# A change to a kernel

A Trainium2 kernel in raw Bass. Each change is traced through the code before it is run; then its result is given, and at the end why.

## The inputs

The reference program's inputs, by name, type and shape:

~~~text
L0_attn_x: float32 [4, 1024, 128]
L0_attn_qkv_w: float32 [384, 128]
L0_attn_temperature: float32 [16, 1, 1]
L0_attn_proj_w: float32 [128, 128]
L0_attn_proj_b: float32 [128]
L0_ffn_weight_q: int8 [128, 128]
L0_ffn_weight_scale: float32 [128]
L0_ffn_bias: float32 [128]
L1_attn_Wq: float32 [128, 128]
L1_attn_Wk: float32 [128, 128]
L1_attn_Wv: float32 [128, 128]
L1_attn_q_gamma: float32 [8]
L1_attn_q_beta: float32 [8]
L1_attn_k_gamma: float32 [8]
L1_attn_k_beta: float32 [8]
L1_attn_Wo: float32 [128, 128]
L1_attn_bo: float32 [128]
L1_ffn_w_gate: int32 [384, 128]
L1_ffn_w_up: int32 [384, 128]
L1_ffn_w_down: int32 [128, 384]
~~~

## The kernel

This version passes the check below. Parts that the changes do not touch are left out, as marked.

~~~python
from contextlib import ExitStack
import numpy as np
import concourse.bass as bass
from concourse import mybir
ALU = mybir.AluOpType
ACT = mybir.ActivationFunctionType
AX = mybir.AxisListType
F32 = mybir.dt.float32
F32R = mybir.dt.float32r
BF16 = mybir.dt.bfloat16
I32 = mybir.dt.int32
I8 = mybir.dt.int8
P = 128
B, S, C = 4, 1024, 128
H, D = 16, 8
GH = 4
GB = H // GH
HR = P // GH
SR = HR // 2
HALF = 512
NH2 = S // HALF
KT = S // P
TC = HALF // P
# ... lines 24 to 26 left out
PARTS = 2
PRODUCTS = PARTS * PARTS
SLOTS = 3
PS = 8
KB = 4
VB = 4
BK = HALF // 32
ACC, SIDE = 6, 7
# ... lines 35 to 38 left out
BOUND = 60.0
# ... lines 40 to 44 left out
NP = len(PASSES)
# ... lines 46 to 69 left out
STEPS = []
# ... lines 71 to 73 left out
NS = len(STEPS)
HOLDS = [[s for s in range(NS) if p_ in [x[0] for x in STEPS[s][1]]] for p_ in range(NP)]
FIRST, LAST_STEP = [x[0] for x in HOLDS], [x[-1] for x in HOLDS]
STEPS = [(*x, FIRST[x[0]] == s, LAST_STEP[x[0]] == s) for s, x in enumerate(STEPS)]
# ... lines 78 to 103 left out
FIRST_KEYS = [("prep", 1, "pe", "qkT", 1), ("prep", 1, "dve", "scale_q", 0), ("prep", 1, "pe", "qkT", 0)]
def lanes():
# ... lines 106 to 109 left out
        if PASSES[p][3] == GB - 1 and p < NP - 1:
            turns += [(None, p, "dve", "yT", p), (None, p, "pe", "proj", p)]
    return {"p": FIRST_KEYS + [u for c in range(2, NCH) for u in unit("prep", c)],
            "m": [u for c in range(NCH) for u in unit("mid", c)] + unit("last", NCH - 2),
# ... lines 114 to 120 stand in the diff
tm - m p m < <m < <mmmpm < mp <m mp <m mp m tm <t t <mm
<mp <m <mmp mm - <pmm pp |mm <mm mm |m |pm tm - <m - m <p mm <mm
m p <m p < <mmpm p m |t <tm t | <mm mtp | <mp <mm < mt m
tt <m <llm mlmm <mm <mmm |l |ml m pm ppm m <mm <l t <lm <lmm <lm p |lm
lm l < mm < l <m l <l <pl <llt <p t <tll <mmp mm mp <l <mp mm
p m m |t <mm <mmp mm m < pmp mp pm mp <m <m <mmp ttm m tm <m
# ... lines 127 to 143 left out
    assert all(next(x, None) is None for x in left.values())
# ... lines 145 to 148 left out
    for name, c, e, what, k in [x for items in SIDE_ORDER for x in items]:
# ... lines 150 to 153 left out
FILL = number_fills()
def slot_of(name, c, what, k):
    for s, items in enumerate(SIDE_ORDER):
        for x in items:
            if (x[0], x[1], x[3], x[4]) == (name, c, what, k):
                return s
    assert (name, c) in (("prep", 0), ("prep", 1), ("last", NCH - 1)), (name, c, what, k)
    return -1 if name == "prep" else NS + 1
def check_order():
    for p, (layer, b, qh, g) in enumerate(PASSES):
        job = ("prep", "mid")[layer]
# ... lines 165 to 172 left out
class Chain:
    def __init__(self, eng, sem):
        self.eng, self.sem, self.n = eng, sem, 0
    def step(self, ins):
        self.n += 1
        ins.then_inc(self.sem, 1)
        return self.n
    def need(self):
        self.eng.wait_ge(self.sem, self.n)
    def link(self, ins):
        self.step(ins)
        self.need()
def bc(ap, shape):
    return ap.to_broadcast(shape)
def rsqrt_first(v, ch, y, x, t):
    ch.link(v.tensor_scalar(y.bitcast(I32), x.bitcast(I32), -0.5, float(RSQRT_SEED), ALU.mult, ALU.add))
    ch.link(v.scalar_tensor_tensor(out=t, in0=y, scalar=-RSQRT_STEP, in1=y, op0=ALU.mult, op1=ALU.mult))
    ch.link(v.tensor_tensor(t, t, x, ALU.mult))
    ch.link(v.scalar_tensor_tensor(out=y, in0=t, scalar=RSQRT_STEP * 2.38924456, in1=y, op0=ALU.add, op1=ALU.mult))
def rsqrt_second(v, ch, y, x, t):
    root = 0.375 ** 0.5
    ch.link(v.scalar_tensor_tensor(out=t, in0=y, scalar=root, in1=y, op0=ALU.mult, op1=ALU.mult))
    ch.link(v.tensor_tensor(t, t, x, ALU.mult))
    ch.link(v.scalar_tensor_tensor(out=t, in0=t, scalar=-1.25 / root, in1=t, op0=ALU.add, op1=ALU.mult))
    ch.link(v.scalar_tensor_tensor(out=y, in0=t, scalar=1.875, in1=y, op0=ALU.add, op1=ALU.mult))
def program(nc, a, ctx):
    sb = lambda n, s, d: ctx.enter_context(nc.sbuf_tensor(n, s, d))
    sem = lambda n: ctx.enter_context(nc.semaphore(n))
    parts_dram = nc.dram_tensor("parts_scratch", (2, 2, B, GB * P, S), F32, kind="Internal").ap()
# ... lines 202 to 210 stand in the diff
    w_hid = sb("w_hid", [P, 2, HID], F32R)
    w_down = sb("w_down", [P, HID], F32)
    vecs = sb("vecs", [P, 4, C], F32)
    small = sb("small", [P, H + 4 * D], F32)
    temp = small[:, 0:H]
    gb = small[:, H:H + 4 * D].rearrange("p (n u d) -> p n u d", n=2, u=2)
    rope = sb("rope", [P, KT, 2, D], F32)
    rot = sb("rot", [P, 3, KT, 2, D], F32)
    ident = sb("ident", [P, P], F32)
    ident_b = sb("ident_b", [P, P], BF16)
    q_st = sb("q_st", [P, KB, HALF], F32R)
    k_st = sb("k_st", [P, KB, S], F32R)
# ... lines 223 to 228 left out
    far = sb("far", [P, 2], I32)
# ... lines 230 to 236 left out
    xT = sb("xT", [P, 2, HALF], F32)
    th_end = [xT[:, n, :] for n in range(2)]
    warm = sb("warm", [P, HALF], BF16)
    job = {}
    for name in ("prep", "mid"):
        job[name] = {
            "qkv": sb(f"{name}_qkv", [P, TC, 3 * C], F32),
            "qk": sb(f"{name}_qk", [P, TC, 2 * C], F32), "st": sb(f"{name}_st", [P, 3, TC * 32], F32),
            "part": sb(f"{name}_part", [P, 2, PARTS, HALF], F32R),
        }
    tok = {}
    for name in ("mid", "last"):
        y12 = sb(f"{name}_y12", [P, 2, TC, C], F32)
        tok[name] = {
            "st": sb(f"{name}_tok", [P, 7, 2 * TC], F32), "bn": sb(f"{name}_bn", [P, TC, 6], F32),
# ... lines 252 to 257 stand in the diff
    yTp = sb("yTp", [P, PARTS, HALF], F32R)
    cst = sb("cst", [P, 3, 2 * H], F32)
    yo = sb("yo", [P, TC, C], F32)
    xq = sb("xq", [P, TC, C], BF16)
    xqT = sb("xqT", [P, HALF], BF16)
    hT = sb("hT", [P, NJ, HALF], F32)
    w_hid_i = hT[:].bitcast(I32).rearrange("p j s -> p (j s)")[:, 0:3 * HID].rearrange("p (n c) -> p n c", n=3)
    th = sb("th", [P, 2, HALF], F32)
# ... lines 266 to 278 stand in the diff
    v_in, more_v_in = sem("v_in"), sem("more_v_in")
    scores_ready = sem("scores_ready")
    probs_ready = sem("probs_ready")
    masked = sem("masked")
    sums_ready = sem("sums_ready")
    sums_turned = sem("sums_turned")
# ... lines 285 to 291 stand in the diff
    end_shift, end_norm_act, out_act = sem("end_shift"), sem("end_norm_act"), sem("out_act")
    named = lambda what: {n: sem(f"{n}_{what}") for n in job}
    qkv_copied = sem("qkv_copied")
    v_stored = named("v_stored")
    qk_ready = named("qk_ready")
    parts_ready = sem("parts_ready")
    parts_out = {n: [sem(f"{n}_{x}_out") for x in ("q", "k")] for n in job}
    second_k_out = sem("second_k_out")
    own = {n: sem(f"{n}_own") for n in ("prep", "mid", "last", "turn")}
    xq_ready = sem("xq_ready")
    bias_added = sem("bias_added")
    attn_ready, norm_ready = sem("attn_ready"), {n: sem(f"{n}_norm") for n in tok}
    tanh_ready, out_ready, y_out = sem("tanh_ready"), sem("out_ready"), sem("y_out")
    row_scores, row_read, shift_made = sem("row_scores"), sem("row_read"), sem("shift_made")
# ... lines 306 to 312 stand in the diff
    PAIR = 2 * P
    pair = lambda h: slice(h * PAIR, (h + 1) * PAIR)
    tiles = lambda h: slice(2 * h, 2 * h + 2)
    TURN_BANK, DOWN_BANK = (4, 5), (ACC, SIDE, 0, 1)
    HOLD = (5, 18, 2, 2, 6)
    th_of = lambda j: th[:, 0, :] if j == 0 else th_end[j - 1]
    tiles_of = lambda c: slice((c % NH2) * TC, (c % NH2 + 1) * TC)
    def chunks_needed(layer, b, qh):
        return b * NH2 + (NH2 if layer == 0 else qh + 1)
    def first_rows(eng, p, u, dst, y):
        part = job["prep"]["part"][p * HR:(p + 1) * HR, u, y % PARTS if u else y // PARTS, :]
        eng.dma_start(dst[y:P:PRODUCTS, p, 0:HALF].bitcast(F32), part.bitcast(F32)).then_inc(rows_in[p], 16)
    def parts_sent(eng, name, u, n):
        pools = (name, u) == ("prep", 1) and n > 1
        eng.wait_ge(parts_out[name][u], 16 * PARTS * (n - pools))
        if pools:
            eng.wait_ge(second_k_out, 16 * PARTS)
    def wait_copied(eng, name, c):
        if (name, c) in (("prep", 0), ("prep", 1)):
            eng.wait_ge(qkv_copied, c + 1)
        else:
            eng.wait_ge(side_read, FILL[name, c, "qkv", TC - 1] + 1)
    def send_parts(eng, name, c, u):
        if (name, c) == ("prep", 0):
            eng.wait_ge(parts_ready, 2 - u)
        else:
            eng.wait_ge(side_read, FILL[name, c, "qkT", u] + 1)
        view = parts_dram[layer_job.index(name), u, c // NH2].rearrange("(r y) s -> r y s", y=PRODUCTS)
        for p in range(PARTS):
            y = slice(p, PRODUCTS, PARTS) if u else slice(p * PARTS, (p + 1) * PARTS)
            eng.dma_start(view[:, y, (c % NH2) * HALF:(c % NH2 + 1) * HALF],
                         bc(buffers(name, c)["part"][:, u, p, :].bitcast(F32).unsqueeze(1), [P, PARTS, HALF])
                         ).then_inc(second_k_out if (name, c, u) == ("prep", 1, 1) else parts_out[name][u], 16)
    block = ctx.enter_context(nc.Block())
    @block.sync
    def _(sp):
        def load_x(c):
            if c >= 2:
                wait_copied(sp, "prep", c - 2)
            sp.dma_start(xT[:, c % 2, :], a["xT"][:, c * HALF:(c + 1) * HALF]).then_inc(x_in[c % 2], 16)
        def rows(p, u, dst, cols, done):
            layer, b, qh, g = PASSES[p]
            sp.dma_start(dst.bitcast(F32), parts_dram[layer, u, b, g * P:(g + 1) * P, cols]).then_inc(done, 16)
        def load_rows(p):
# ... lines 357 to 359 left out
            if p >= KB:
                sp.wait_ge(scores_ready, 2 * (LAST_STEP[p - KB] + 1))
# ... lines 362 to 366 left out
        def store_out(c):
            if c == NCH - 1:
                for h in range(2):
                    sp.wait_ge(*((out_act, 1) if h else (out_ready, c + 1)))
                    sp.dma_start(a["out"][c * HALF + h * PAIR:c * HALF + (h + 1) * PAIR, :].rearrange("(t p) c -> p t c", p=P),
                                 yo[:, tiles(h), :]).then_inc(y_out, 16)
                return
# ... lines 374 to 379 stand in the diff
                         (w_ffn8[:], a["w0_ffn"]), (w_hid_i[:, 0, :], a["w_gate"]),
                         (w_hid_i[:, 1, :], a["w_up"]),
                         (w_hid_i[:, 2, :].rearrange("p (j c) -> p j c", j=NJ),
                          a["w_down"].rearrange("(j p) c -> p j c", p=P)),
                         (vecs[:].rearrange("p n c -> p (n c)"), a["vecs"].partition_broadcast(P)),
                         (rope[:].rearrange("p t a d -> p t (a d)"), a["rope"].rearrange("(t p) a -> p t a", p=P))):
            sp.dma_start(dst, src).then_inc(late_in, 16)
# ... lines 387 to 395 stand in the diff
        far_scores = sp.value_load(far_any[0:1, 0:1], min_val=0, max_val=1)
        sp.wait_ge(side_read, FILL["prep", 1, "qkT", 1] + 1)
        for y in range(PRODUCTS):
            sp.dma_start(k_st[y:P:PRODUCTS, 0, HALF:S].bitcast(F32),
                         job["mid"]["part"][0:P // PRODUCTS, 1, y % PARTS, :].bitcast(F32)).then_inc(more_rows_in, 16)
# ... lines 401 to 405 left out
        def shift_rows(p):
            sp.wait_ge(shift_copied, p + 1)
            sp.dma_start(shift_dram.rearrange("r (t q) -> (r t) q", q=P), shiftT[:]).then_inc(shift_out, 16)
            sp.wait_ge(shift_out, p * 16 + 16)
            for h in range(GH):
                sp.dma_start(shift_st[h * HR:h * HR + PARTS, p % 2, :].bitcast(F32),
                             shift_dram[h * PARTS:(h + 1) * PARTS, :]).then_inc(shift_in, 16)
        todo = [(first_slot(p), 0, "shifts", p, None) for p in range(NP)]
# ... lines 414 to 426 left out
        todo.sort(key=lambda x: x[:2])
# ... lines 428 to 452 left out
    def _(pool):
# ... lines 454 to 475 left out
        def add_bias(p):
            layer, b, qh, g = PASSES[p]
            c = b * NH2 + qh
            if p == GB - 1:
                pool.wait_ge(late_in, 16 * NLATE)
                pool.wait_ge(x_first_in, 16)
            elif p == 2 * GB - 1:
                pool.wait_ge(x_rest_in, 16 * (NCH - 1))
            if layer:
                pool.wait_ge(side_filled, FILL["mid", c, "normT", 0] + 1)
            g_.tensor_tensor(x_all[:, c, :, :], x_all[:, c, :, :], bc(vecs[:, 3 * layer, :].unsqueeze(1), [P, TC, C]),
                             ALU.add).then_inc(bias_added, 1)
        def mask(s):
# ... lines 489 to 496 left out
        pool.wait_ge(qkv_copied, 1)
        pool.sem_inc(v_stored["prep"], 1)
        pool.wait_ge(pool_consts, 4)
        copy_v(0, slice(0, TC)).then_inc(v_in, 1)
        store_v("prep", 1)
        pool.wait_ge(v_stored["prep"], 2)
        copy_v(0, slice(TC, KT)).then_inc(more_v_in, 1)
        g_.memset(v_st[:, 1:VB], 0.0).then_inc(pool_consts, 1)
        g_.memset(future[:], 0.0).then_inc(pool_consts, 1)
        pool.wait_ge(pool_consts, 6)
        g_.memset(v_st[:, 1:VB:2, :, :, SR + D:SR + D + 1], 1.0).then_inc(pool_consts, 1)
        g_.memset(v_st[:, 2, :, :, D:D + 1], 1.0).then_inc(pool_consts, 1)
        g_.affine_select(out=future[:], in_=future[:], compare_op=ALU.is_ge, fill=-1e38, base=0,
                         pattern=[[-1, P]], channel_multiplier=1).then_inc(pool_consts, 1)
        g_.tensor_copy(ident_b[:], ident[:]).then_inc(pool_consts, 1)
        send_parts(pool, "prep", 1, 1)
        pool.wait_ge(pool_consts, 10)
        g_.memset(shift_parts[:].bitcast(F32), 0.0).then_inc(pool_consts, 1)
        g_.memset(ones_st[:].bitcast(F32), 1.0).then_inc(pool_consts, 1)
        todo = [(s + 1, 0, "mask", s) for s in range(NS) if STEPS[s][3]]
        for p in range(1, NP):
            layer, b, qh, g = PASSES[p]
            got = [slot_of(layer_job[layer], c, "qkv", TC - 1) for c in range(chunks_needed(layer, b, qh))]
            todo.append((max([LAST_STEP[p - VB] + 3 if p >= VB else 0] + [s + 1 for s in got]), 2, "load", p))
        for name in job:
            for c in range(2 if name == "prep" else 0, NCH):
                todo.append((slot_of(name, c, "qkv", TC - 1) + 1, 1, name, c))
        todo += [(FIRST[p - 1], 3, "bias", p) for p in range(GB - 1, NP, GB)]
        todo.sort(key=lambda x: x[:2])
        for _, _, what, n in todo:
            if what == "bias":
                add_bias(n)
            elif what == "mask":
                mask(n)
            elif what == "load":
                load_v(n)
            else:
                store_v(what, n)
    @block.scalar
    def _(act):
        def tanh(c, j):
# ... lines 538 to 569 stand in the diff
            for pr in range(2):
                k = 2 * s + pr
                act.wait_ge(scores_ready, k + 1)
                nc.scalar.activation(probs[:, k % PS, :, 0:w], slot(k)[:, :, 0:w], ACT.Exp).then_inc(probs_ready, 1)
# ... lines 574 to 584 left out
        for t in range(2, TC):
            scaled(t, tok["last"]["y1"][:, t, :], ps[:, t, 0:P]).then_inc(end_norm_act, 1)
        for h in range(2):
            act.wait_ge(end_turned, h + 1)
            nc.scalar.activation(yTp[:, 0, pair(h)], ps[:, TURN_BANK[h], 0:PAIR], ACT.Copy).then_inc(end_high, 1)
        for j in range(NJ):
            act.wait_ge(end_filled, 2 * j + 1)
            nc.scalar.activation(th_of(j), ps[:, 2 * j, :], ACT.Tanh, scale=0.5 / 127).then_inc(tanh_ready, 1)
# ... lines 593 to 598 left out
    def _(pe):
        mm, tp = nc.tensor.matmul, nc.tensor.transpose
        def turn4(src, dst, idn):
            for t in range(TC):
                last_ = tp(dst[:, t * P:(t + 1) * P], src(t), idn[:])
            return last_
# ... lines 605 to 607 left out
        def quarters(dst, src, w, first=True, last=True):
            for n in range(P // HR):
                row = slice(n * HR, (n + 1) * HR)
                last_ = mm(dst[row, :], src[:, row], w, start=first, stop=last)
            return last_
        def down(k):
            for j in range(NJ):
                last_ = quarters(side[:, k * P:(k + 1) * P], hT[:, j, k * P:(k + 1) * P], w_down[:, j * P:(j + 1) * P],
                                 j == 0, j == NJ - 1)
            return last_
        def end():
# ... lines 619 to 629 left out
            for t in range(TC):
                pe.wait_ge(*((end_norm, t + 1) if t < 2 else (end_norm_act, t - 1)))
                last_ = tp(ps[:, TURN_BANK[t // 2], t % 2 * P:(t % 2 + 1) * P], tok["last"]["y1"][:, t, :], ident[:])
                if t % 2:
                    last_.then_inc(end_turned, 1)
            hold(HOLD[2], 0)
            part = lambda u, j, n: mm(ps[:, 2 * j + u, :], w_hid[:, u, j * P:(j + 1) * P], yTp[:, n, :],
# ... lines 637 to 641 left out
            for u in range(2):
                part(u, 0, 1).then_inc(end_filled, 1)
            for j in range(1, NJ):
                for u in range(2):
                    part(u, j, 0)
                    part(u, j, 1).then_inc(end_filled, 1)
# ... lines 648 to 650 left out
            for j in range(NJ):
                pe.wait_ge(h_ready, j + 1)
                for t in range(TC):
                    if j == 0 and t >= 2:
                        residual(t)
                    last_ = mm(ps[:, DOWN_BANK[t], 0:P], hT[:, j, t * P:(t + 1) * P],
                               w_down[:, j * P:(j + 1) * P], start=False, stop=(j == NJ - 1))
                    if j == NJ - 1:
                        last_.then_inc(end_down, 1)
                for _ in range(HOLD[3 + j] if j < NJ - 1 else 0):
# ... lines 661 to 668 stand in the diff
                    pe.wait_ge(late_consts, 1)
                pe.wait_ge(attn_ready, k // GB + 1)
                for t in range(TC):
                    last_ = quarters(side[:, t * P:(t + 1) * P], attn[:, t * P:(t + 1) * P], w_out[:, layer, :])
            elif what == "normT":
                pe.wait_ge(norm_ready[lane(name, c)], norm_number(name, c))
                last_ = turn4(lambda t: x_all[:, c, t, :] if name == "mid" else tok[lane(name, c)]["y1"][:, t, :], side, ident)
            elif what == "xqT":
                pe.wait_ge(xq_ready, c + 1)
                last_ = turn4(lambda t: xq[:, t, :], side_b, ident_b)
            elif what == "ffn":
                for t in range(TC):
                    last_ = mm(side[:, t * P:(t + 1) * P], xqT[:, t * P:(t + 1) * P], w_ffn[:], start=True, stop=True)
            elif what == "qkv":
                src = xT[:, c % 2] if name == "prep" else yT
                if name == "prep" and k == 0:
                    pe.wait_ge(x_in[c % 2], c // 2 * 16 + 16)
                last_ = quarters(side[:, 0:3 * C], src[:, k * P:(k + 1) * P], w_qkv[0 if name == "prep" else 1])
            elif what == "qkT":
                pe.wait_ge(qk_ready[name], 2 * c + 2 - k)
                last_ = turn4(lambda t: buffers(name, c)["qk"][:, t, k * C:(k + 1) * C], side, ident)
            elif what in ("gate", "up"):
                for n in range(PARTS):
                    last_ = mm(side, w_hid[:, 0 if what == "gate" else 1, k * P:(k + 1) * P], yTp[:, n, :],
                               start=(n == 0), stop=(n == PARTS - 1))
            elif what == "down":
                last_ = down(k)
            last_.then_inc(side_filled, 1)
        def scores(k, shifted):
# ... lines 698 to 704 stand in the diff
                pe.wait_ge(more_rows_in, 16 * PRODUCTS)
            if k % 2 == 0 and tiles_[0][0:2] == (1, TC):
                pe.wait_ge(second_rows_in, 16)
            if k >= SLOTS:
                pe.wait_ge(probs_ready, k - SLOTS + 1)
            for p, kt, lo, at, n in tiles_:
                for e in range(2):
                    h = k % 2 * 2 + e
                    row = slice(h * HR, (h + 1) * HR)
                    last_ = mm(slot(k)[:, e, at:at + n], k_st[row, p % KB, kt * P:(kt + 1) * P],
                               q_st[row, p % KB, lo:HALF], start=True, stop=not shifted)
                    if shifted:
                        row = slice(h * HR, h * HR + PARTS)
                        last_ = mm(slot(k)[:, e, at:at + n], ones_st[row, :], shift_st[row, p % 2, lo:HALF], start=False, stop=True)
            last_.then_inc(scores_ready, 1)
        def sums(s):
# ... lines 721 to 732 left out
            for x, (p, kt, lo, at, n) in enumerate(tiles_):
                for h in range(GH):
                    last_ = mm(acc[HR * h:HR * (h + 1), lo:HALF], v_st[:, p % VB, kt, h, :],
                               probs[:, (2 * s + h // 2) % PS, h % 2, at:at + n], start=FIRST[p] == s and p % 2 == 0 and x == 0,
                               stop=LAST_STEP[p] == s and p % 2 == 1 and x == len(tiles_) - 1, skip_group_check=True)
            last_.then_inc(sums_ready, 1)
        def shifts(p):
# ... lines 740 to 743 left out
            if p == 0:
                pe.wait_ge(more_rows_in, 16 * PRODUCTS)
# ... lines 746 to 749 left out
            for r in range(NR):
# ... lines 751 to 755 left out
                for kh in range(-(-keys // HALF)):
                    w = min(HALF, keys - kh * HALF)
                    last_ = mm(ps[:, 2 * (r % 2) + kh, 0:w], q_st[row, p % KB, t * P:(t + 1) * P],
                               k_st[row, p % KB, kh * HALF:kh * HALF + w], start=True, stop=True)
                last_.then_inc(row_scores, 1)
            pe.wait_ge(shift_made, p + 1)
            tp(ps[:, 4, 0:P], shift_parts[:].bitcast(F32).rearrange("p z h a t -> p (z h a t)"), ident[:]).then_inc(shiftT_ps, 1)
            pe.wait_ge(shift_in, 64 * (p + 1))
        def keep_warm(n, bank):
# ... lines 765 to 811 stand in the diff
            end()
        with pe.If(far_scores < 1):
            steps(False)
# ... lines 815 to 817 left out
    def _(dve):
        v = nc.vector
        tt, ts, stt = v.tensor_tensor, v.tensor_scalar, v.scalar_tensor_tensor
        chain = {n: Chain(dve, own[n]) for n in own}
        cc = Chain(dve, sem("consts_own"))
        shift_chain = Chain(dve, shift_own)
        def first_consts():
# ... lines 825 to 843 stand in the diff
            ch.link(ts(far[:, 1:2], m[:, 1:2], BOUND, None, ALU.is_gt))
            ch.link(tt(far_any[:], far[:, 0:1], far[:, 1:2], ALU.max))
            dve.sem_inc(flags_made, 1)
        def later_consts(what, k):
            ch = cc
            full, half = [P, KT, 2, D], [P, KT, 2, D // 2]
            by_pos = lambda n, j: gb[:, n, :, j].unsqueeze(1)
# ... lines 851 to 856 left out
            elif what == "centre":
                heads = w_qkv[1][:, 0:2 * C].rearrange("p (h d) -> p h d", d=D)
                mean = cst[:, 2, :]
# ... lines 860 to 876 left out
        def layernorm(name, what, src, dst, done=None):
            ch, s_, bn = chain[name], tok[name]["st"], tok[name]["bn"]
# ... lines 879 to 882 left out
            elif what == "ln_aggr":
# ... lines 884 to 886 left out
                mv = s_[:, 0, :].rearrange("p (t a) -> p t a", a=2)
# ... lines 888 to 898 left out
        def rows_norm(name, c, what):
            j, ch = buffers(name, c), chain[name]
            qk, sq, out, s_ = j["qkv"][:, :, 0:2 * C], j["sq"], j["qk"], j["st"]
            if (name, c) == ("prep", 0):
                qk = ps[:, 0:TC, 0:2 * C]
            n = TC * (2 if name == "prep" else 2 * H)
            if name == "prep":
                by = lambda x: x.rearrange("p t (u c) -> p t u c", c=C)
                per = lambda k: s_[:, k, 0:n].rearrange("p (t u) -> p t u", u=2)
                wide = [P, TC, 2, C]
            else:
                by = lambda x: x.rearrange("p t (h d) -> p t h d", d=D)
                per = lambda k: s_[:, k, 0:n].rearrange("p (t h) -> p t h", t=TC)
                wide = [P, TC, 2 * H, D]
# ... lines 913 to 1035 left out
        def read(name, c, what, k):
            fill = FILL[name, c, what, k]
# ... lines 1038 to 1045 left out
            elif what == "normT" and name == "last":
                ch = chain[lane(name, c)]
                ch.link(v.tensor_copy(yTp[:, 0, :], side))
                tt(yTp[:, 1, :], side, yTp[:, 0, :].bitcast(F32), ALU.subtract).then_inc(side_read, 1)
            elif what == "normT":
                v.tensor_copy(yT[:], side).then_inc(side_read, 1)
            elif what == "xqT":
                v.tensor_copy(xqT[:], side_b).then_inc(side_read, 1)
            elif what == "ffn":
                ch, y2, xs = chain[name], tok[name]["y2"], tok[name]["st"][:, 5, 0:TC]
                for t in range(TC):
                    op = stt(out=y2[:, t, :], in0=side_t[:, t, :], scalar=xs[:, t:t + 1], in1=vecs[:, 1, :],
                             op0=ALU.mult, op1=ALU.mult)
                    op.then_inc(side_read, 1) if t == TC - 1 else ch.step(op)
                ch.need()
                got()
            elif what == "qkv":
# ... lines 1063 to 1066 left out
                v.tensor_copy(job[name]["qkv"][:, k, :], side[:, 0:3 * C]).then_inc(side_read, 1)
                if k == TC - 1:
                    got()
            elif what == "qkT":
                part, ch = buffers(name, c)["part"], chain[name]
                if k == 1 and c and (name, c) != ("prep", 1):
                    for u in range(2):
                        parts_sent(dve, name, u, c)
                if k == 1 and (name, c) == ("mid", 0):
                    for u in range(2):
# ... lines 1077 to 1083 stand in the diff
                    stt(out=part[:, 0, 1, :], in0=side, scalar=tcol, in1=part[:, 0, 0, :].bitcast(F32), op0=ALU.mult,
                        op1=ALU.subtract).then_inc(side_read, 1)
                else:
                    ch.link(v.tensor_copy(part[:, k, 0, :], side))
                    tt(part[:, k, 1, :], side, part[:, k, 0, :].bitcast(F32), ALU.subtract).then_inc(side_read, 1)
            elif what == "gate":
                v.tensor_copy(gate_sb[:, k % 2, :], side).then_inc(side_read, 1)
            elif what == "up":
                dve.wait_ge(tanh_ready, c * NJ + (k + 1))
                chain[lane(name, c)].link(stt(out=th[:, k % 2, :], in0=th[:, k % 2, :], scalar=1.0, in1=gate_sb[:, k % 2, :], op0=ALU.add, op1=ALU.mult))
                stt(out=hT[:, k, :], in0=side, scalar=0.5 / 127 ** 3, in1=th[:, k % 2, :], op0=ALU.mult,
                    op1=ALU.mult).then_inc(side_read, 1)
            elif what == "down":
                b = tok[lane(name, c)]
                tt(b["y2"][:, k, :], side_t[:, k, :], b["y1"][:, k, :], ALU.add).then_inc(side_read, 1)
                if k == TC - 1:
                    got()
        def shifts(p):
# ... lines 1102 to 1117 left out
            tt(shift_parts[:, 0, :, 1, :], m, shift_parts[:, 0, :, 0, :].bitcast(F32),
               ALU.subtract).then_inc(shift_made, 1)
            dve.wait_ge(shiftT_ps, p + 1)
            ch.link(v.tensor_copy(shiftT[:], ps[0:GH * PARTS * TC, 4, 0:P]))
            dve.sem_inc(shift_copied, 1)
# ... lines 1123 to 1147 stand in the diff
            for s in range(NS + 1):
                if shifted:
                    for p in range(NP):
                        if first_slot(p) == s:
                            shifts(p)
                units([x for x in SIDE_ORDER[s] if x not in FIRST_KEYS])
# ... lines 1154 to 1158 left out
        for n, ch in chain.items():
# ... lines 1160 to 1163 left out
def rope_table():
    pos = np.arange(S, dtype=np.float32)[:, None]
    di = np.arange(0, D, 2, dtype=np.float32) / np.float32(D)
    theta = pos * np.exp(-di * np.float32(np.log(10000.0)), dtype=np.float32)
    cos = np.repeat(np.cos(theta), 2, axis=1)
# ... lines 1169 to 1174 stand in the diff
    import concourse.bacc as bacc
    from concourse.bass_utils import run_bass_kernel_spmd as run
    g = {k: np.asarray(v) for k, v in inputs.items()}
# ... lines 1178 to 1184 stand in the diff
        "w_gate": g["L1_ffn_w_gate"].T, "w_up": g["L1_ffn_w_up"].T, "w_down": g["L1_ffn_w_down"].T,
        "vecs": np.concatenate([g["L0_attn_proj_b"], g["L0_ffn_weight_scale"], g["L0_ffn_bias"], g["L1_attn_bo"]]),
        "small": np.concatenate([g["L0_attn_temperature"].reshape(H), g["L1_attn_q_gamma"], g["L1_attn_k_gamma"],
                                 g["L1_attn_q_beta"], g["L1_attn_k_beta"]]),
        "rope": rope_table(),
    }
    arrays = {k: np.ascontiguousarray(v) for k, v in arrays.items()}
# ... lines 1192 to 1199 left out
~~~

## The check

Each version is built for the chip and then run in the instruction-level simulator with its race detector on. The run must end, and the outputs must be finite and agree with the reference within bounds. A version can fail by a data race, a semaphore race, a deadlock, NaN or inf, wrong values, a read of memory that it has not written, or a refusal by the build. The simulator fills memory that was never written with NaN and refuses most reads of bytes that still belong to an earlier tile.

## Change 1, to the kernel above

~~~diff
--- before.py
+++ after.py
@@ -114,7 +114,7 @@
             "l": [u for c in range(NCH - 2) for u in unit("last", c)],
             "c": unit("consts", 0), "t": turns}
 ORDER = """
-p p p - - - - <pc c <cp < p - <pp - pp |tc < <p pp
+- - - - - p p p <pcc <cp < p - <pp - pp |tc < <p pp
 < <p < <p - <p - <p < pp <p <p |ttp |p |tm mmmm < <pmm m p
 - <m < |mmm <mm m | |mmm tm - m - <m - <m mm <mpmm < <mm pm
 < <mp < <m t <tm t <mm <mpmm <m mm |p mmp mm <m |mm - |m |mpm p
@@ -202,9 +202,10 @@
     shift_dram = nc.dram_tensor("shift_scratch", (GH * PARTS, HALF), F32, kind="Internal").ap()
     x_all = sb("x_all", [P, NCH, TC, C], F32)
     v_all = sb("v_all", [P, 2, 2, KT, C], F32)
-    w_cols = sb("w_cols", [P, 6 * C + 4], F32)
-    w_qkv = [w_cols[:, 0:3 * C], w_cols[:, 3 * C + 4:6 * C + 4]]
-    tcol = w_cols[:, 3 * C:3 * C + 1]
+    w_cols = sb("w_cols", [P, 6 * C + 8], F32)
+    w_qkv = [w_cols[:, 0:3 * C], w_cols[:, 3 * C + 8:6 * C + 8]]
+    tcol, first_tcol = w_cols[:, 3 * C:3 * C + 1], w_cols[:, 3 * C + 1:3 * C + 2]
+    low_q, sign_q, low_k, sign_k = [w_cols[:, 3 * C + n:3 * C + n + 1] for n in range(2, 6)]
     w_out = sb("w_out", [P, 2, C], F32)
     w_ffn8 = sb("w_ffn8", [P, C // 4], I32)
     w_ffn = sb("w_ffn", [P, C], BF16)
@@ -252,6 +253,9 @@
             "y1": y12[:, 0], "y2": y12[:, 1], "both": y12,
         }
     job["prep"]["sq"] = job["prep"]["qk"]
+    first_qk = job["prep"]["qkv"][:].rearrange("p t c -> p (t c)")[:, 0:TC * 2 * HR * PRODUCTS].rearrange(
+        "p (t u f y) -> p t u f y", t=TC, u=2, y=PRODUCTS)
+    first_sign = job["mid"]["part"][:, 0, :, :]
     job["mid"]["sq"] = tok["mid"]["both"][:].rearrange("p a t c -> p (a t c)").rearrange("p (t c) -> p t c", t=TC)
     yT = sb("yT", [P, HALF], F32)
     squares = attn[:, 0:C]
@@ -266,13 +270,13 @@
     gate_sb = sb("gate_sb", [P, 2, HALF], F32)
     ps = ctx.enter_context(nc.psum_tensor("ps", [P, 8, HALF], F32))
     acc, side = ps[:, ACC, :], ps[:, SIDE, :]
-    head_bank = {1: ps[:, TC, :], 0: ps[:, TC + 1, :]}
+    FIRST_BANK, V_BANK = (5, 4), 5
     side_b = side.bitcast(BF16)[:, 0:HALF]
     def slot(k):
         q = k % SLOTS
         return ps[:, 2 * q:2 * q + 2, :]
     w_in, small_in, late_in = sem("w_in"), sem("small_in"), sem("late_in")
-    x_first_in, x_rest_in, head_copied = sem("x_first_in"), sem("x_rest_in"), sem("head_copied")
+    x_first_in, x_rest_in = sem("x_first_in"), sem("x_rest_in")
     pool_consts, flags_made, late_consts = sem("pool_consts"), sem("flags_made"), sem("late_consts")
     rows_in = [sem(f"rows_in{n}") for n in range(KB)]
     more_rows_in, second_rows_in = sem("more_rows_in"), sem("second_rows_in")
@@ -285,7 +289,8 @@
     side_filled, side_read = sem("side_filled"), sem("side_read")
     x_in = [sem(f"x_in{n}") for n in range(2)]
     warm_ready, head_qkv, norms_ready = sem("warm_ready"), sem("head_qkv"), sem("norms_ready")
-    tcol_made, head_high = sem("tcol_made"), sem("head_high")
+    tcol_made, first_scaled, first_turned = sem("tcol_made"), sem("first_scaled"), sem("first_turned")
+    first_signed, first_made = sem("first_signed"), sem("first_made")
     head_turned, end_filled, h_ready, end_down = sem("head_turned"), sem("end_filled"), sem("h_ready"), sem("end_down")
     end_attn, end_proj, end_norm, end_turned = sem("end_attn"), sem("end_proj"), sem("end_norm"), sem("end_turned")
     end_high, end_low = sem("end_high"), sem("end_low")
@@ -306,7 +311,8 @@
     shiftT_ps, shift_copied, shift_own = sem("shiftT_ps"), sem("shift_copied"), sem("shift_own")
     shift_out, shift_in = sem("shift_out"), sem("shift_in")
     POOL_CONSTS = 11
-    WARM = (10, 4, 0, 22, 7)
+    HEAD_SQUARES = 2
+    WARM = (8, 7)
     NLATE = 9
     layer_job = ("prep", "mid")
     buffers = lambda name, c: job["mid" if (name, c) == ("prep", 1) else name]
@@ -374,6 +380,8 @@
             sp.wait_ge(out_ready, c + 1)
             sp.dma_start(a["out"][c * HALF:(c + 1) * HALF, :].rearrange("(t p) c -> p t c", p=P), yo[:]).then_inc(y_out, 16)
         load_x(0)
+        sp.wait_ge(w_in, 16)
+        sp.wait_ge(x_in[0], 16)
         load_x(1)
         for dst, src in ((w_qkv[1], a["w1_qkv"]),
                          (w_out[:, 0, :], a["w0_proj"]), (w_out[:, 1, :], a["w1_out"]),
@@ -387,9 +395,6 @@
         load_x(2)
         for u, dst in ((1, k_st), (0, q_st)):
             sp.wait_ge(parts_ready, 2 - u)
-            for y in range(PRODUCTS // 2):
-                first_rows(sp, 0, u, dst, y)
-        for u, dst in ((1, k_st), (0, q_st)):
             for y in range(PRODUCTS):
                 first_rows(sp, 1, u, dst, y)
         sp.wait_ge(flags_made, 1)
@@ -538,32 +543,30 @@
             act.wait_ge(side_read, FILL["last", c, "gate", j] + 1)
             nc.scalar.activation(th[:, j % 2, :], gate_sb[:, j % 2, :], ACT.Tanh, scale=0.5 / 127).then_inc(tanh_ready, 1)
         def head():
-            act.dma_start(w_cols[:, 0:3 * C + 1], a["w0_qkv"]).then_inc(w_in, 16)
+            act.dma_start(w_cols[:, 0:3 * C + 6], a["w0_qkv"]).then_inc(w_in, 16)
             act.dma_start(small[:], a["small"].partition_broadcast(P)).then_inc(small_in, 16)
-            def square(c, t):
-                for u in range(2):
-                    done = 2 * (c * TC + t) + u
-                    if done:
-                        act.wait_ge(norms_ready, done)
-                    nc.scalar.activation(squares, ps[:, c * TC + t, u * C:(u + 1) * C], ACT.Square,
-                                         accum_out=buffers("prep", c)["st"][:, 0, 2 * t + u:2 * t + u + 1]).then_inc(norms_ready, 1)
+            def square(n, src, sums_):
+                if n:
+                    act.wait_ge(norms_ready, n)
+                nc.scalar.activation(squares, src, ACT.Square, accum_out=sums_).then_inc(norms_ready, 1)
+            act.wait_ge(head_qkv, 1)
             for t in range(TC):
-                act.wait_ge(head_qkv, t + 1)
-                square(0, t)
-            nc.scalar.activation(v_all[:, 0, 0, tiles_of(0), :], ps[:, 0:TC, 2 * C:3 * C], ACT.Copy).then_inc(qkv_copied, 1)
+                square(t, ps[:, ACC, t * P:(t + 1) * P], job["prep"]["st"][:, 0, 2 * t:2 * t + 1])
+            act.wait_ge(head_qkv, 3)
+            nc.scalar.activation(v_all[:, 0, 0, tiles_of(0), :], ps[:, V_BANK, :].rearrange("p (t c) -> p t c", t=TC),
+                                 ACT.Copy).then_inc(qkv_copied, 1)
             for t in range(TC):
-                if t == TC - 1:
+                act.wait_ge(head_qkv, 4 + t)
+                for u in range(2 if t < HEAD_SQUARES else 0):
+                    square(TC + 2 * t + u, ps[:, t, u * C:(u + 1) * C], job["mid"]["st"][:, 0, 2 * t + u:2 * t + u + 1])
+                if t == HEAD_SQUARES:
                     act.wait_ge(tcol_made, 1)
-                    act.wait_ge(head_turned, 2)
-                    nc.scalar.activation(job["prep"]["part"][:, 0, 0, :], head_bank[0], ACT.Copy, scale=tcol).then_inc(head_high, 1)
-                act.wait_ge(head_qkv, TC + t + 1)
-                square(1, t)
-                nc.scalar.activation(buffers("prep", 1)["qkv"][:, t, :], ps[:, TC + t, 0:3 * C], ACT.Copy).then_inc(
-                    head_copied if t < TC - 1 else qkv_copied, 1)
-            for u, dst in ((1, k_st), (0, q_st)):
-                act.wait_ge(parts_ready, 2 - u)
-                for y in range(PRODUCTS // 2, PRODUCTS):
-                    first_rows(act, 0, u, dst, y)
+                    for u in (1, 0):
+                        act.wait_ge(first_turned, 2 - u)
+                        nc.scalar.activation(first_sign[:, u, :], ps[:, FIRST_BANK[u], :], ACT.Copy,
+                                             scale=(sign_q, sign_k)[u]).then_inc(first_signed, 1)
+                op = nc.scalar.activation(job["mid"]["qkv"][:, t, :], ps[:, t, 0:3 * C], ACT.Copy)
+            op.then_inc(qkv_copied, 1)
         head()
         for s in range(NS):
             p, tiles_, w, m, first, last = STEPS[s]
@@ -661,8 +664,7 @@
                     mm(ps[:, SIDE, 0:P], warm[:, 0:P], warm[:, 0:P], start=False, stop=False)
         def stage(name, c, what, k):
             fill = FILL[name, c, what, k]
-            if fill:
-                pe.wait_ge(side_read, fill)
+            pe.wait_ge(*((side_read, fill) if fill else (parts_ready, 2)))
             if what == "proj":
                 layer, b, qh, g = PASSES[k]
                 if k == GB - 1:
@@ -698,7 +700,7 @@
             s, tiles_ = k // 2, STEPS[k // 2][1]
             for p in dict.fromkeys(x[0] for x in tiles_):
                 if k % 2 == 0 and FIRST[p] == s:
-                    pe.wait_ge(rows_in[p % KB], 32 * (p // KB + 1) + (32 * PRODUCTS - 32 if p % KB < 2 else 0))
+                    pe.wait_ge(*((first_made, 2) if not p else (rows_in[p % KB], 32 * (p // KB + 1) + {0: -32, 1: 32 * PRODUCTS - 32}.get(p % KB, 0))))
                     if shifted:
                         shifts(p)
             if k % 2 == 0 and tiles_[0][0:2] == (0, TC):
@@ -765,47 +767,57 @@
             for _ in range(n):
                 mm(ps[:, bank, :], warm[:, 0:P], warm[:], start=True, stop=True)
         pe.wait_ge(warm_ready, 1)
-        keep_warm(WARM[0], SIDE)
+        keep_warm(WARM[0], 0)
         pe.wait_ge(w_in, 16)
-        for c in range(2):
-            pe.wait_ge(x_in[c], 16)
+        pe.wait_ge(x_in[0], 16)
+        for n, bank in enumerate((ACC, SIDE, V_BANK)):
             for t in range(TC):
-                mm(ps[:, c * TC + t, 0:3 * C], xT[:, c, t * P:(t + 1) * P], w_qkv[0],
-                   start=True, stop=True).then_inc(head_qkv, 1)
+                last_ = mm(ps[:, bank, t * P:(t + 1) * P], xT[:, 0, t * P:(t + 1) * P], w_qkv[0][:, n * C:(n + 1) * C],
+                           start=True, stop=True)
+            last_.then_inc(head_qkv, 1)
+        pe.wait_ge(x_in[1], 16)
+        for t in range(TC):
+            mm(ps[:, t, 0:3 * C], xT[:, 1, t * P:(t + 1) * P], w_qkv[0], start=True, stop=True).then_inc(head_qkv, 1)
         pe.wait_ge(pool_consts, 2)
+        pe.wait_ge(qkv_copied, 1)
+        pe.wait_ge(first_scaled, 1)
         for u in (1, 0):
-            pe.wait_ge(head_copied, 2 - u)
-            keep_warm(WARM[2 - u], TC + 1 - u)
-            pe.wait_ge(qk_ready["prep"], 2 - u)
-            turn4(lambda t: job["prep"]["qk"][:, t, u * C:(u + 1) * C], head_bank[u], ident).then_inc(head_turned, 1)
-        pe.wait_ge(qkv_copied, 1)
-        keep_warm(WARM[3], 0)
-        pe.wait_ge(qkv_copied, 2)
+            for t in range(TC):
+                last_ = tp(ps[:, FIRST_BANK[u], t * P:(t + 1) * P], first_qk[:, t, u, :, :].rearrange("p f y -> p (f y)"), ident[:])
+            last_.then_inc(first_turned, 1)
         pe.wait_ge(flags_made, 1)
         far_scores = pe.value_load(far_any[0:1, 0:1], min_val=0, max_val=1)
+        pe.wait_ge(qkv_copied, 2)
+        def head_turn(u):
+            pe.wait_ge(qk_ready["prep"], 2 - u)
+            if not u:
+                pe.wait_ge(parts_ready, 1)
+            turn4(lambda t: job["prep"]["qk"][:, t, u * C:(u + 1) * C], side, ident).then_inc(head_turned, 1)
         def steps(shifted):
             if shifted:
+                head_turn(1)
+                head_turn(0)
                 for name, c, e, what, k in FIRST_KEYS:
                     if e == "pe":
                         stage(name, c, what, k)
-            pe.wait_ge(parts_ready, 2)
             for k in range(SLOTS):
                 scores(k, shifted)
             if not shifted:
-                stage("prep", 1, "qkT", 1)
+                head_turn(1)
             for s in range(NS + 1):
                 for k in (2 * s + 3, 2 * s + 4):
                     if k < 2 * NS:
                         scores(k, shifted)
                     if k % 2 and s in BETWEEN:
                         sums(s - 1)
-                    if k < WARM[4]:
+                    if k < WARM[1] and not (s == 0 and not shifted):
                         keep_warm(2, ACC)
+                if s == 0 and not shifted:
+                    head_turn(0)
                 if s and s not in FRONT and s not in BETWEEN:
                     sums(s - 1)
                 for name, c, e, what, k in SIDE_ORDER[s]:
-                    if e == "pe" and (name, c, e, what, k) != FIRST_KEYS[0] and \
-                            not (shifted and (name, c, e, what, k) in FIRST_KEYS):
+                    if e == "pe" and not (shifted and (name, c, e, what, k) in FIRST_KEYS):
                         stage(name, c, what, k)
                 if s in FRONT:
                     sums(s - 1)
@@ -825,19 +837,24 @@
             v.memset(warm[:], 0.0).then_inc(warm_ready, 1)
             ch = cc
             dve.wait_ge(w_in, 16)
-            ch.link(v.reciprocal(tcol, tcol))
-            ch.link(ts(tcol, tcol, 1.0 / D, None, ALU.mult))
+            both = w_cols[:, 3 * C:3 * C + 2]
+            ch.link(v.reciprocal(both, both))
+            ch.link(ts(both, both, 1.0 / D, None, ALU.mult))
+            of_q = w_cols[:, 3 * C + 2:3 * C + 4]
+            ch.link(ts(of_q, of_q, first_tcol, None, ALU.mult))
             dve.sem_inc(tcol_made, 1)
             dve.wait_ge(small_in, 16)
             ch.link(v.reciprocal(temp, temp))
             ch.link(ts(gb[:, :, 0, :], gb[:, :, 0, :], float(D) ** -0.5, None, ALU.mult))
-        def flags():
+        def flags(part):
             ch = cc
             m = cst[:, 0, :]
-            ch.link(v.tensor_reduce(m[:, 0:1], temp, AX.X, ALU.max,
-                                    apply_absolute_value=True))
-            ch.link(ts(far[:, 0:1], m[:, 0:1], BOUND * D, None, ALU.is_gt))
-            ch.link(v.tensor_reduce(m[:, 2:4], gb[:, 0, :, :], AX.X, ALU.max, apply_absolute_value=True))
+            if not part:
+                ch.step(v.tensor_reduce(m[:, 0:1], temp, AX.X, ALU.max, apply_absolute_value=True))
+                ch.step(v.tensor_reduce(m[:, 2:4], gb[:, 0, :, :], AX.X, ALU.max, apply_absolute_value=True))
+                return
+            ch.need()
+            ch.step(ts(far[:, 0:1], m[:, 0:1], BOUND * D, None, ALU.is_gt))
             ch.link(v.tensor_reduce(m[:, 4:6], gb[:, 1, :, :], AX.X, ALU.add, apply_absolute_value=True))
             ch.link(stt(out=m[:, 2:4], in0=m[:, 2:4], scalar=float(D) ** 0.5, in1=m[:, 4:6], op0=ALU.mult, op1=ALU.add))
             ch.link(stt(out=m[:, 1:2], in0=m[:, 2:3], scalar=2.0 * MARGIN, in1=m[:, 3:4], op0=ALU.mult, op1=ALU.mult))
@@ -1077,7 +1094,6 @@
                         parts_sent(dve, "prep", u, 2)
                     dve.wait_ge(more_rows_in, 16 * PRODUCTS)
                 if k == 1 and (name, c) == ("prep", 2):
-                    dve.wait_ge(rows_in[0], 32 * PRODUCTS)
                     dve.wait_ge(rows_in[1], 32 * PRODUCTS)
                 if name == "prep" and k == 0:
                     ch.link(ts(part[:, 0, 0, :], side, tcol, None, ALU.mult))
@@ -1123,25 +1139,55 @@
         def units(items):
             for name, c, e, what, k in items:
                 read(name, c, what, k) if e == "pe" else piece(name, c, what, k)
+        def head():
+            ch, part, qk = chain["prep"], job["prep"]["part"], job["prep"]["qk"]
+            per = lambda c, k: buffers("prep", c)["st"][:, k, 0:2 * TC].rearrange("p (t u) -> p t u", u=2)
+            by_t = lambda x: x.rearrange("p (t c) -> p t c", t=TC)
+            roots = lambda c: [rows_norm("prep", c, what) for what in ("rs1", "rs2")]
+            dve.wait_ge(head_qkv, 2)
+            bn, mv, mean2 = tok["last"]["bn"], tok["last"]["st"][:, 0, :], tok["last"]["st"][:, 1, 0:TC]
+            mean, var = mv[:, 0:2 * TC:2], mv[:, 1:2 * TC:2]
+            for t in range(TC):
+                ch.step(v.bn_stats(bn[:, t, :], by_t(side)[:, t, :]))
+            ch.need()
+            for t in range(TC):
+                ch.step(v.bn_aggr(mv[:, 2 * t:2 * t + 2], bn[:, t, :]))
+            ch.need()
+            ch.link(stt(out=mean2, in0=mean, scalar=float(C), in1=mean, op0=ALU.mult, op1=ALU.mult))
+            ch.link(stt(out=per(0, 0)[:, :, 1], in0=var, scalar=float(C), in1=mean2, op0=ALU.mult, op1=ALU.add))
+            dve.wait_ge(norms_ready, TC)
+            roots(0)
+            for u in (1, 0):
+                op = tt(first_qk[:, :, u, :, :], by_t(ps[:, ACC + u, :])[:, :, 0:HR].unsqueeze(3).to_broadcast([P, TC, HR, PRODUCTS]),
+                        per(0, 1)[:, :, u].unsqueeze(2).unsqueeze(3).to_broadcast([P, TC, HR, PRODUCTS]), ALU.mult)
+                op.then_inc(first_scaled, 1)
+            flags(1)
+            for u, dst in ((1, k_st[:, 0, 0:HALF]), (0, q_st[:, 0, :])):
+                dve.wait_ge(first_signed, 2 - u)
+                stt(out=dst, in0=ps[:, FIRST_BANK[u], :], scalar=(low_q, low_k)[u], in1=first_sign[:, u, :].bitcast(F32),
+                    op0=ALU.mult, op1=ALU.add).then_inc(first_made, 1)
+            for u in (1, 0):
+                tt(qk[:, :, u * C:(u + 1) * C], by_t(ps[:, ACC + u, :]), bc(per(0, 1)[:, :, u].unsqueeze(2), [P, TC, C]),
+                   ALU.mult).then_inc(qk_ready["prep"], 1)
+            dve.wait_ge(head_turned, 1)
+            ch.link(v.tensor_copy(part[:, 1, 0, :], side))
+            tt(part[:, 1, 1, :], side, part[:, 1, 0, :].bitcast(F32), ALU.subtract).then_inc(parts_ready, 1)
+            dve.wait_ge(head_turned, 2)
+            ch.link(ts(part[:, 0, 0, :], side, tcol, None, ALU.mult))
+            stt(out=part[:, 0, 1, :], in0=side, scalar=tcol, in1=part[:, 0, 0, :].bitcast(F32), op0=ALU.mult,
+                op1=ALU.subtract).then_inc(parts_ready, 1)
+            dve.wait_ge(qkv_copied, 2)
+            late = slice(HEAD_SQUARES, TC)
+            wide = lambda x: x.rearrange("p t (u c) -> p t u c", u=2)
+            rest = job["mid"]["sq"][:, late, :]
+            ch.link(tt(rest, job["mid"]["qkv"][:, late, 0:2 * C], job["mid"]["qkv"][:, late, 0:2 * C], ALU.mult))
+            ch.link(v.tensor_reduce(per(1, 0)[:, late, :], wide(rest), AX.X, ALU.add))
+            dve.wait_ge(norms_ready, TC + 2 * HEAD_SQUARES)
+            roots(1)
+            rows_norm("prep", 1, "scale_k")
         first_consts()
-        flags()
-        for c in range(2):
-            dve.wait_ge(norms_ready, 2 * TC * (c + 1))
-            for what in ("rs1", "rs2"):
-                rows_norm("prep", c, what)
-            dve.wait_ge(qkv_copied, c + 1)
-            rows_norm("prep", c, "scale_k")
-            if c == 0:
-                rows_norm("prep", c, "scale_q")
-                part, ch = job["prep"]["part"], chain["prep"]
-                dve.wait_ge(head_turned, 1)
-                ch.link(v.tensor_copy(part[:, 1, 0, :], head_bank[1]))
-                ch.link(tt(part[:, 1, 1, :], head_bank[1], part[:, 1, 0, :].bitcast(F32), ALU.subtract))
-                dve.sem_inc(parts_ready, 1)
-                dve.wait_ge(head_high, 1)
-                ch.link(stt(out=part[:, 0, 1, :], in0=head_bank[0], scalar=tcol, in1=part[:, 0, 0, :].bitcast(F32),
-                            op0=ALU.mult, op1=ALU.subtract))
-                dve.sem_inc(parts_ready, 1)
+        flags(0)
+        head()
         units(FIRST_KEYS)
         far_scores = dve.value_load(far_any[0:1, 0:1], min_val=0, max_val=1)
         def steps(shifted):
@@ -1169,6 +1215,10 @@
     sin = np.repeat(np.sin(theta), 2, axis=1)
     sin[:, :D // 2] *= -1
     return np.ascontiguousarray(np.concatenate([cos, sin], axis=1), dtype=np.float32)
+def low_and_sign():
+    y = np.arange(P) % PRODUCTS
+    low = np.stack([y // PARTS, y % PARTS]).astype(np.float32)
+    return np.stack([low[0], 1 - 2 * low[0], low[1], 1 - 2 * low[1]], axis=1)
 def rows_by_pass(w):
     return w.reshape(GB, GH, D, C).transpose(1, 0, 2, 3).reshape(P, C)
 def kernel(**inputs):
@@ -1178,7 +1228,8 @@
     x = g["L0_attn_x"].reshape(B * S, C)
     arrays = {
         "x": x, "xT": x.T,
-        "w0_qkv": np.concatenate([g["L0_attn_qkv_w"].T, np.repeat(g["L0_attn_temperature"].reshape(H), D)[:, None]], axis=1),
+        "w0_qkv": np.concatenate([g["L0_attn_qkv_w"].T, np.repeat(g["L0_attn_temperature"].reshape(H), D)[:, None],
+                                  np.repeat(g["L0_attn_temperature"].reshape(H)[:GH], HR)[:, None], low_and_sign()], axis=1),
         "w0_proj": rows_by_pass(g["L0_attn_proj_w"].T), "w0_ffn": g["L0_ffn_weight_q"].T,
         "w1_qkv": np.concatenate([g["L1_attn_Wq"].T, g["L1_attn_Wk"].T, g["L1_attn_Wv"].T], axis=1),
         "w1_out": rows_by_pass(g["L1_attn_Wo"].T),
~~~

### Trace

1. Hunks in order.
- ORDER: first row shifted. The first five slots are now empty.
- w_cols: 6C+4 becomes 6C+8, with first_tcol, low_q, sign_q, low_k and sign_k in columns 3C+1 to 3C+5.
- first_qk aliases prep "qkv"; first_sign aliases mid "part" u-slot 0.
- FIRST_BANK=(5,4) and V_BANK=5 replace head_bank.
- Semaphores head_copied and head_high go; first_scaled, first_turned, first_signed and first_made come.
- SP: load_x(1) waits for w_in and x_in[0]; the `first_rows` copies for pass 0 are no longer sent.
- ACT head: squares of q from ACC, V copy from bank 5, chunk 1 copies from banks 0 to 3, sign copies from banks 5 and 4.
- PE: the first stage waits for parts_ready 2; pass 0 waits for first_made 2; the head matmuls, early transposes and head_turn are new.
- DVE: constants, flags in two parts, new head(), and a removed rows_in[0] wait.
- Host: four extra columns from low_and_sign and one of repeated temperatures.

2. Column widths. The host array has 3C + 1 + 1 + 4 = 3C+6 columns, and the DMA writes `w_cols[:, 0:3 * C + 6]`. w_qkv[1] starts at 3C+8, so nothing overlaps. `both` is 3C to 3C+2, and `of_q` is 3C+2 to 3C+4, meaning low_q and sign_q, multiplied by first_tcol. All are chained with link before `sem_inc(tcol_made, 1)`. This closes.

3. Head matmuls. n=0,1,2 write ACC (6), SIDE (7) and bank 5, 4×128 columns each, and head_qkv reaches 1, 2, 3. Chunk 1 then writes banks 0 to 3, giving 4 to 7. The ACT side waits 1, then 3, then 4+t; DVE waits 2. ACT reads bank 6, DVE bank 7, while PE writes 5 or 0 to 3. These are distinct banks. DVE touches bank 6 only after `dve.wait_ge(norms_ready, TC)`, when all four q squares are complete. The keep_warm writes in bank 0 are by PE itself, ahead of chunk 1. No conflict appears here.

4. Does the V copy out of bank 5 finish before the transposes enter it? ACT increments qkv_copied on that copy, and PE has `pe.wait_ge(qkv_copied, 1)` before the loop. It closes for bank 5; bank 4 is unused before.

5. Are the transposes' SBUF inputs written? DVE runs `for u in (1, 0):` with `tt(first_qk[:, :, u, :, :], ...)` and `op.then_inc(first_scaled, 1)` inside that loop. The value is therefore 1 after the k half (u=1) and 2 after the q half (u=0). PE runs `pe.wait_ge(first_scaled, 1)` once, outside its loop. Trip u=1 reads `first_qk[:, t, 1, :, :]` for t=0..3, which value 1 covers. Trip u=0 reads `first_qk[:, t, 0, :, :]`, written by the DVE instruction whose completion makes the value 2. No PE wait stands between the two trips.

6. Could another wait order the q half? The PE waits before it are warm_ready, w_in, x_in[0], x_in[1], pool_consts 2, qkv_copied 1 and first_scaled 1. qkv_copied 1 comes from ACT after head_qkv 3 and its own squares; ACT does not wait for first_scaled. The DVE tt for u=0 is issued after that for u=1, so value 1 says nothing of it. The Trainium skill's big-picture page says that engines run in parallel and synchronise only through semaphores. The last PE transposes of u=0 (t=3) follow seven others, which gives time but no ordering; u=0, t=0 follows only four. The read of first_qk's q half is unordered against its write, on every schedule.

7. Does the reverse side add anything? The ACT sign copies wait for first_turned 1, then 2, and DVE waits for first_signed 1, then 2, before reading banks 4 and 5. Both chains count correctly. The k half's path is clean; the q half carries whatever the race gives into q_st.

8. Score banks. PE waits for qkv_copied 2 before scores write banks 0 to 3, and that increment sits on ACT's last chunk 1 copy, in a strict FIFO queue. Scores k=2 writes banks 4 and 5 after first_made 2 was met at k=0, when DVE's two reads of these banks are complete. This closes.

9. SIDE and ACC reuse. head_turn(1) waits for qk_ready 1, so DVE's read of SIDE for u=1 is complete. head_turn(0) waits for qk_ready 2 and parts_ready 1, so the k parts have left SIDE. `stage` with fill 0 waits for parts_ready 2. keep_warm on ACC is skipped at s=0 when not shifted, and at s=1 it follows head_turn(0), past qk_ready 2. In the shifted path both turns come first. It closes.

10. Row counts. Pass 1 gets 4 y × 2 tensors × 16 = 128, and the wait is 32 + 128 − 32 = 128. Pass 4 wants 32·2 − 32 = 32, which matches rows_in[0] without head rows. Pass 0's q_st and the columns 0:HALF of its k_st are written by DVE and guarded by first_made. The removed rows_in[0] wait protected DMAs that no longer exist.

11. Aliases. first_qk needs 4·2·32·4 = 1024 elements of 1536. first_sign in mid part is read by DVE before DVE later writes prep 1 parts there. Chunk 1 goes to mid qkv, and `sq` for its late tiles lies in the mid token buffer; DVE orders those accesses with link. load_x(2) follows qkv_copied 1, after the head_qkv 3 matmuls have read xT[0]. These close.

12. Flags. part 0 makes two steps, and part 1 begins with `ch.need()`; the ts on far is a step, and the next link waits for the whole count. ORDER's parsing lines are partly left out, so its slot total cannot be checked.

13. Weighing. The one open access is PE's u=0 transpose input: the wait is for 1 where the write is the second increment. It is unordered on all schedules, so the race detector should name it. If timing were bad, the q half could also be read unwritten, but the unordered pair is the surer report. The forecast is a data race on first_qk between DVE's second scaling and PE's transposes.

Verdict before the run: it fails with a data race (chance of passing: 4 in 100).

### Result

The version failed with a data race.

~~~text
RaceCondition: Single-core race (core 0)
READ(prep_qkv) without proper synchronization with prior op WRITE(prep_qkv) which is DVE instruction #29, but this READ is only synchronized with DVE instructions through #28.
Prior Instruction I-21739 : DVE TensorTensor out=[dt.float32@prep_qkv_set:[[1536, 128], [256, 4], [1, 128]]] in=[dt.float32@ps_set+3072:[[4096, 128], [128, 4], [1, 32], [0, 4]], dt.float32@prep_st_set+128:[[384, 128], [2, 4], [0, 32], [0, 4]]] op=AluOpType.mult  update:S[first_scaled]++1
Current Instruction I-3899 :  PE Matmult out=[dt.float32@ps_set+2560:[[4096, 128], [1, 128]]] in=[dt.float32@ident_set:[[128, 128], [1, 128]], dt.float32@prep_qkv_set:[[1536, 128], [1, 128]]] start_tensor_calc=True stop_tensor_calc=True is_transpose=True tile_size=(128, 128) tile_position=(0, 0) 
~~~

## Trying a fix

Steps 5 and 6 already found this fault. The message's READ of prep_qkv is PE's transpose into ps offset 2560, bank 5, so u=0; the unsynchronized write is DVE instruction #29, the second first_scaled increment, while PE's single wait covers DVE only through #28.

~~~diff
--- before.py
+++ after.py
@@ -781,6 +781,6 @@
         pe.wait_ge(pool_consts, 2)
         pe.wait_ge(qkv_copied, 1)
-        pe.wait_ge(first_scaled, 1)
         for u in (1, 0):
+            pe.wait_ge(first_scaled, 2 - u)
             for t in range(TC):
                 last_ = tp(ps[:, FIRST_BANK[u], t * P:(t + 1) * P], first_qk[:, t, u, :, :].rearrange("p f y -> p (f y)"), ident[:])
~~~

The wait becomes 1 before the u=1 transposes and 2 before the u=0 ones, so each half of first_qk is complete when PE reads it. DVE issues both scalings without waiting for PE's transposes, so no cycle arises. No semaphore total changes. What remains is a second fault hidden behind this stop: the aliases of prep_qkv and mid_part, the ORDER slots, or a left-out line; the trace's closed counts make that the smaller risk. Chance of passing: 88 in 100.

The patched version deadlocked.

~~~text
DeadlockException: Deadlock detected!
simulate(): machine quiescent with 22 timeline(s) still parked — deadlock:
  core 0 I-1506: parked on SemWait { wait: SyncWait { sync_type: semaphore, id: 122, ant_name: Some("side_read"), wait_mode: sem_ge_imm, wait_value: Some(1), wait_reg: None }, receive_overhead_ns: 8 }
  core 0 I-21794: parked on SemWait { wait: SyncWait { sync_type: semaphore, id: 121, ant_name: Some("side_filled"), wait_mode: sem_ge_imm, wait_value: Some(1), wait_reg: None }, receive_overhead_ns: 7 }
  core 0 I-21796: parked on DeviceAcquire { device: Engine { engine: DVE, component: WAIT_STAGE }, role: OTHER, parts: DeviceParts { mask: 65535, mode: 0 } }
  core 0 I-21797: parked on DeviceAcquire { device: Engine { engine: DVE, component: WAIT_STAGE }, role: OTHER, parts: DeviceParts { mask: 65535, mode: 0 } }
[cut]
~~~

### A second try, on top of the first

The first fault is gone, and one that it hid now shows. One timeline wants side_read 1 and another, likely DVE, wants side_filled 1; PE's wait is not in the printed part, as the message is cut. DVE sits in units(FIRST_KEYS) until PE runs the chunk 1 k turn. The change removed that stage from before steps and put it in slot 5, whose scores and most sums come before its stages. SP sends the late keys of pass 0, and Pool leaves send_parts(pool, "prep", 1, 1) for load_v(1), only after side_read 1. If a score or sum before that stage needs these rows or pass 1's values, likely sums(4) at s = 5, the ring closes. This repair places the stage before such consumers. The ORDER row is the place: slots 0 to 2 serve both possible rings, and the Pool order stays.

~~~diff
--- before.py
+++ after.py
@@ -115,5 +115,5 @@
             "c": unit("consts", 0), "t": turns}
 ORDER = """
-- - - - - p p p <pcc <cp < p - <pp - pp |tc < <p pp
+p p p - - - - - <pcc <cp < p - <pp - pp |tc < <p pp
 < <p < <p - <p - <p < pp <p <p |ttp |p |tm mmmm < <pmm m p
 - <m < |mmm <mm m | |mmm tm - m - <m - <m mm <mpmm < <mm pm
~~~

At slot 0 PE has finished both head turns, and the stage waits only for parts_ready 2 and qk_ready 3, which DVE reaches without later PE work. Then side_read 1 frees SP and Pool. The row keeps nine entries before <cp and the same p and c counts, so order checks should hold. The risk is a ring through left-out lines, or a race or wrong value in the new head that the stop hid. Chance of passing: 77 in 100.

The patched version passed the check.

The pass confirms both edits together, not the ring: which score or sum waited, in left-out lines, stays a guess, and the pass shows no chip result. The race is cured, and the deadlock by undoing the `ORDER` shift, which gives up the first keys' later slots 5 to 7. "Before steps" is inexact: unshifted, the stage stood inside `steps`, after the first `SLOTS` scores.

## Why change 1 failed

The deciding rule comes from the code's counts and the Trainium skill's big-picture page: engines run in parallel and are ordered only by semaphores. A wait for a first increment orders nothing of the second. Before the change, `pe.wait_ge(qk_ready["prep"], 2 - u)` inside PE's loop gave each half its own count.

The second fault has another rule: a stage must be issued before any work on its own engine that waits, through other engines, for that stage's result. PE turns the chunk 1 keys, DVE splits them, and Pool's `send_parts` waits for that read before it reaches `load_v`. With the turn in slot 5, PE likely needed what lies behind Pool or SP first. Earlier the turn preceded the slot loop.

A chip could be harmed by the race too: once the first count is met, four transposes are all that delays PE before it reads q data that nothing guarantees, and stale values could go through bank 5 into `q_st` (not run).

The trace in hindsight. The forecast was right. Steps 5 and 6 decided it: the increment sits inside DVE's loop, the single wait for 1 sits outside PE's loop, and no other PE wait implies the second increment.

Recounted: `first_qk` 4·2·32·4 = 1024 of 1536 elements; pass 1 rows 8·16 = 128; pass 4 wait 64 − 32 = 32.

Step 13 speaks of one open access; the deadlock after the first try shows that more was open. Step 1 noted that the `ORDER` row had shifted, and step 12 left only its slot total open. The trace never followed SP's late key rows and Pool's `send_parts` against the later slots of the first keys. With the row put back to slots 0 to 2 the patched version passed, so the placement mattered; which consumer closed the ring rests on left-out lines. Step 7's clean k path is not contradicted.

To carry over. When a producer increments a semaphore once per loop trip and the consumer loops over the same halves, check that each trip's read comes after a wait that covers its own half. The wait value may rise with each trip, or one wait before the loop may ask for the full count; one wait for the first count covers only the first half. When a stage moves to a later slot, follow each engine that waits for it, and what lies behind that wait in its queue, and check that the stage's own engine needs none of it before the new slot.
